# A change to a kernel

A Trainium2 kernel in raw Bass. Each change is traced through the code before it is run; then its result is given, and at the end why.

## The inputs

The reference program's inputs, by name, type and shape:

~~~text
L0_attn_x: float32 [4, 512, 128]
L0_attn_Wq: float32 [128, 128]
L0_attn_bq: float32 [128]
L0_attn_Wk: float32 [128, 128]
L0_attn_bk: float32 [128]
L0_attn_Wv: float32 [128, 256]
L0_attn_bv: float32 [256]
L0_attn_Wg: float32 [128, 256]
L0_attn_bg: float32 [256]
L0_attn_Wo: float32 [256, 128]
L0_attn_bo: float32 [128]
L0_ffn_wqkv: float32 [2, 128, 1536]
L0_ffn_q_scale: float32 [2, 64]
L0_ffn_k_scale: float32 [2, 64]
L0_ffn_wo: float32 [2, 512, 128]
L0_ffn_ln_g: float32 [2, 128]
L0_ffn_ln_b: float32 [2, 128]
L0_ffn_w1: float32 [2, 128, 682]
L0_ffn_b1: float32 [2, 682]
L0_ffn_w2: float32 [2, 341, 128]
L0_ffn_b2: float32 [2, 128]
L1_attn_Wk: float32 [128, 128]
L1_attn_Wq: float32 [128, 128]
L1_attn_Wv: float32 [128, 128]
L1_attn_Wo: float32 [128, 128]
L1_attn_bo: float32 [128]
L1_attn_kln_g: float32 [8]
L1_attn_kln_b: float32 [8]
L1_attn_qln_g: float32 [8]
L1_attn_qln_b: float32 [8]
L1_ffn_w1_w: float32 [512, 128]
L1_ffn_w1_s: float32 [512]
L1_ffn_w2_w: float32 [512, 128]
L1_ffn_w2_s: float32 [512]
L1_ffn_h1_w: float32 [512, 512]
L1_ffn_h1_s: float32 [512]
L1_ffn_h2_w: float32 [512, 512]
L1_ffn_h2_s: float32 [512]
L1_ffn_w3_w: float32 [128, 512]
L1_ffn_w3_s: float32 [128]
~~~

## The kernel

This version passes the check below. Parts that the changes do not touch are left out, as marked.

~~~python
from contextlib import ExitStack
import concourse.bass as bass
from concourse import mybir
ALU = mybir.AluOpType
ACT = mybir.ActivationFunctionType
F32 = mybir.dt.float32
F32R = mybir.dt.float32r
I32 = mybir.dt.int32
BF16 = mybir.dt.bfloat16
AX = mybir.AxisListType.X
P = 128
S = 512
NT = 4
G = 8
D = 128
H1, K1, V1 = 16, 8, 16
# ... lines 17 to 37 left out
CONSTS, CONSTS_WIDTH = offsets(
    [("ident", 128), ("rot1", 4 * S), ("headmask", 4), ("statemask", H1 * (V1 + 1)), ("chunkdecay", 1),
# ... lines 40 to 45 left out
def build(nc, x, wts, rows, consts, out):
    with ExitStack() as ctx:
# ... lines 48 to 89 left out
        VW = H1 * (V1 + 1)
# ... lines 91 to 97 left out
        v1 = a1["v"].rearrange("p (g h d) -> p g h d", g=G, h=H1)
        gate1 = a1["gate"].rearrange("p (g d) -> p g d", g=G)
        kM1 = a1["kM"].rearrange("p (g d) -> p g d", g=G)
        state = a1["state"].rearrange("p (b h d) -> p b h d", b=2, h=H1)
        on1 = a1["on"].rearrange("p (i h d) -> p i h d", i=2, h=H1)
        oE1 = a1["oE"].rearrange("p (i s) -> p i s", i=2)
        sq1 = a1["sq"].rearrange("p (h d) -> p h d", h=H1)
        cg1 = a1["cg"].rearrange("p (i h d) -> p i h d", i=2, h=H1)
        y1 = a1["y"].rearrange("p (i d) -> p i d", i=2)
# ... lines 107 to 109 left out
        grstd1 = a1["grstd"].rearrange("p (i d) -> p i d", i=2)
        qx1 = [a1[n].rearrange("p (c s) -> p c s", c=4) for n in ("qx", "scaled")]
        x_in = a1["PT"][:, 0:G * D].rearrange("p (g d) -> p g d", g=G)
        PT1 = a1["PT"].rearrange("p (i h d) -> p i h d", i=2, h=H1)
# ... lines 114 to 183 left out
        (pe_qk1, qk1_scaled, qkT_ready, pe_vg, gate_pre, gate_ready, pe_kM, kM_ready, ones_ready, pads1_ready,
         xb1_ready, qx_ready, pe_sc, PT1_ready, pe_o1, oE_ready, pe_back, pe_kv, state_ready, on_ready, gvar_ready,
         grstd_ready, cg_ready, y_ready, pe_yT, yT_ready, pe_wo1, z1_ready) = (counter(n) for n in (
             "pe_qk1", "qk1_scaled", "qkT_ready", "pe_vg", "gate_pre", "gate_ready", "pe_kM", "kM_ready",
             "ones_ready", "pads1_ready", "xb1_ready", "qx_ready", "pe_sc", "PT1_ready", "pe_o1", "oE_ready",
             "pe_back", "pe_kv", "state_ready", "on_ready", "gvar_ready", "grstd_ready", "cg_ready", "y_ready", "pe_yT", "yT_ready",
# ... lines 190 to 298 left out
        def _(pe):
# ... lines 300 to 307 left out
            def gathered(g):
                pe.wait_ge(y_ready, g + 1)
                bank = take(pe, ("yT", g), [(yT_ready, g + 1)], bank=BANK1["yT"])
                transposes(bank, [y1[:, g % 2, 0:P], y1[:, g % 2, P:2 * P]]).then_inc(pe_yT, 1)
# ... lines 312 to 319 left out
            def retention():
# ... lines 321 to 326 left out
                        pe.matmul(bank[:], w_("qk1")[:, kind * P:(kind + 1) * P], hT[:, b, 1:S + 1],
                                  start=True, stop=True).then_inc(pe_qk1, 1)
                def values_gates(b):
                    pe.wait_ge(centred1, CENTRED1)
                    for t in range(NT):
                        g = 4 * b + t
                        bank = take(pe, ("vg", g), [(gate_pre, g + 1)], bank=BANK1["vg"][g])
                        pe.matmul(bank[:], hT[:, b, tile(t)], w_("vg1"), start=True, stop=True).then_inc(pe_vg, 1)
                def key_tokens(b):
                    pe.wait_ge(qkT_ready, 2 * b + 2)
                    bank = take(pe, ("kM", b), [(kM_ready, b + 1)], bank=BANK1["kM"][b])
                    transposes(bank, [kT1[:, b, t * P:(t + 1) * P] for t in range(NT)]).then_inc(pe_kM, 1)
                def scores(g):
                    b, t = divmod(g, NT)
                    pe.wait_ge(qkT_ready, 2 * b + 2)
                    pe.wait_ge(qx_ready, b + 1)
                    for r in range(4):
                        bank = take(pe, ("sc", g, r), [(PT1_ready, 2 * g + r // 2 + 1)], bank=r)
                        rows = slice(32 * r, 32 * r + 32)
                        pe.matmul(bank[:].rearrange("p (c q) -> p c q", c=4), kT1[rows, b, t * P:(t + 1) * P],
                                  qx1[b][rows, :, t * P:(t + 1) * P], start=True, stop=True).then_inc(pe_sc, 1)
                def outputs(g):
                    b, t = divmod(g, NT)
                    bank = take(pe, ("oT1", g), [(oE_ready, g + 1)], bank=BANK1["oT1"])
                    if g == 0:
                        pe.wait_ge(ones_ready, 1)
                        pe.wait_ge(pads1_ready, 1)
                    if t:
                        pe.wait_ge(state_ready, 3 * b + t)
                        for r in range(4):
                            pe.matmul(bank[:, r * P:(r + 1) * P], state[:, b, 4 * r:4 * r + 4, :],
                                      qT1[:, b, t * P:(t + 1) * P], start=(r == 0), stop=False, skip_group_check=True)
                    for r in range(4):
                        pe.wait_ge(PT1_ready, 2 * g + r // 2 + 1)
                        for c in range(4):
                            mm = pe.matmul(bank[32 * c:32 * c + 32, r * P:(r + 1) * P], v1[:, g, 4 * r + c, :],
                                           PT1[:, g % 2, 4 * r + c, :], start=(t == 0 and r == 0), stop=(r == 3),
                                           skip_group_check=True)
                    mm.then_inc(pe_o1, 1)
                    if t < NT - 1:
                        bank = take(pe, ("kv", g), [(state_ready, 3 * b + t + 1)], bank=BANK1["kv"])
                        if t == 0:
                            pe.wait_ge(kM_ready, b + 1)
                        pe.matmul(bank[:, 0:VW].rearrange("p (h d) -> p h d", h=H1), kM1[:, g, :],
                                  v1[:, g, :, 0:V1 + 1], start=True, stop=True).then_inc(pe_kv, 1)
                def back(g):
                    bank = take(pe, ("o1", g), [(on_ready, g + 1)], bank=BANK1["o1"])
                    pe.wait_ge(oE_ready, g + 1)
                    transposes(bank, [oE1[:, g % 2, r * P:(r + 1) * P] for r in range(4)]).then_inc(pe_back, 1)
                for b in range(2):
                    features(b, b, x_first[b], 16, bank=BANK1["xT"][b], src=x_in)
                projected(0)
                values_gates(0)
                projected(1)
                key_tokens(0)
                scores(0)
                values_gates(1)
                key_tokens(1)
                for s in range(1, G + 1):
                    if s < G:
                        scores(s)
                    if s >= 3:
                        gathered(s - 3)
                    outputs(s - 1)
                    if s >= 3:
                        project_heads(s - 3)
                    back(s - 1)
            def window_layer(l):
                src = xM if l == 0 else xi
                def window_features(b):
                    i = 4 * l + b
                    bank = take(pe, ("hT", i), [(hT_ready, i + 1)], bank=BANK2["hT"])
                    if l == 0:
                        pe.wait_ge(xM_ready, NT * (b + 1))
                    else:
                        pe.wait_ge(xf_ready, NT * (b + 1))
                    transposes(bank, [src[:, 4 * b + j, :] for j in range(NT)]).then_inc(pe_hT, 1)
                for s in range(G + 5):
                    def project(n, j, name, done, until):
                        b, t = divmod(n % G, NT)
                        bank = take(pe, (name, n), [until], bank=BANK2[name])
                        pe.matmul(bank[:], hT[:, b, t * P:(t + 1) * P], w_(f"qkv2_{l}")[:, 512 * j:512 * j + 512],
                                  start=True, stop=True).then_inc(done, 1)
                    g = s
                    if g < G:
                        n = G * l + g
                        b, t = divmod(g, NT)
                        if g == 0:
                            window_features(0)
                        if t == 0:
                            pe.wait_ge(hT_ready, 4 * l + b + 1)
                        project(n, 0, "q", pe_q, (swapped_ready, 2 * n + 1))
                        project(n, 1, "k", pe_k, (swapped_ready, 2 * n + 2))
                        if n < 2:
                            gathered(G - 2 + n)
                        if n == G:
                            narrowed(0, 1)
                    g = s - 4
                    if 0 <= g < G:
                        n = G * l + g
                        pe.wait_ge(xa_ready, n + 1)
                        bank = take(pe, ("hs", n), [(hs_kept, n + 1)], bank=BANK2["hs"])
                        mm = pe.matmul(bank[:, 0:64], c_("shift"), xi[:, g, 64:P], start=True, stop=(g % NT == 0))
                        if g % NT:
                            mm = pe.matmul(bank[:, 0:64], c_("carry"), xi[:, g - 1, 64:P], start=False, stop=True)
                        mm.then_inc(pe_hs, 1)
                    g = s
                    if g < G:
                        n = G * l + g
                        project(n, 2, "v", pe_v, (vA_ready, n + 1))
                        if n < 2:
                            project_heads(G - 2 + n)
                        if g == SECOND_AT[l]:
                            window_features(1)
                    g = s - 1
                    if 0 <= g < G:
                        n = G * l + g
                        pe.wait_ge(qn_ready, n + 1)
                        bank = take(pe, ("kT", n), [(kk_ready, n + 1)], bank=BANK2["kT"])
                        transposes(bank, [qk2[:, g % 2, 512 + i * P:512 + (i + 1) * P] for i in range(4)])\
                            .then_inc(pe_kT, 1)
                        pe.wait_ge(q_ready, n + 1)
                        bank = take(pe, ("qT", n), [(qT_ready, n + 1)], bank=BANK2["qT"])
                        transposes(bank, [qk2[:, g % 2, i * P:(i + 1) * P] for i in range(4)]).then_inc(pe_qT, 1)
                    g = s - 3
                    if 0 <= g < G:
                        n = G * l + g
                        pe.wait_ge(o_ready, 2 * n + 2)
                        bank = take(pe, ("oT", n), [(oT_ready, n + 1)], bank=BANK2["oT"])
                        transposes(bank, [o2[:, g % 2, 2 * i:2 * i + 2, :].rearrange("p h d -> p (h d)")
                                          for i in range(4)]).then_inc(pe_oT, 1)
# ... lines 458 to 465 left out
                    if 0 <= g < G:
# ... lines 467 to 473 left out
                        for c in range(2):
                            bank = take(pe, ("S", n, c), [(P_ready, 2 * n + c + 1)], bank=BANK2["S"][c])
                            scores = bank[:].rearrange("p (h j) -> p h j", h=4)
                            if first == 0:
                                pe.matmul(scores, ident_bf[:], band_bf[:, 0:1, :].to_broadcast([P, 4, P]),
                                          start=True, stop=False, skip_group_check=True)
                            else:
                                rows = slice(64 * c, 64 * c + 64)
                                pe.matmul(scores, twin_bf[rows, :], band_bf[rows, 1:2, :].to_broadcast([64, 4, P]),
# ... lines 483 to 704 left out
                              start=True, stop=True).then_inc(done, 1)
            def mlp():
                def wide(name, src, have, done, until, b, ks):
                    pe.wait_ge(have, 4 * (b + 1))
                    for k in ks:
                        i = 4 * b + k
                        bank = take(pe, (name, i), [(until, i + 1)])
                        for c in range(4):
                            mm = pe.matmul(bank[:], w_(name)[:, 512 * c + k * P:512 * c + (k + 1) * P],
                                           src[:, b, c, :], start=(c == 0), stop=(c == 3))
                        mm.then_inc(done, 1)
                def narrow(b):
                    for t in range(NT):
                        g = NT * b + t
                        bank = take(pe, ("w3", g), [(out_ready, g + 1)])
                        pe.matmul(bank[:, 0:P], ident, xM[:, g, :], start=True, stop=False, skip_group_check=True)
                    pe.wait_ge(h2_ready, 4 * (b + 1))
                    pe.wait_ge(w3s_ready, 1)
                    for t in range(NT):
                        g = NT * b + t
                        for c in range(4):
                            mm = pe.matmul(held(("w3", g))[:, 0:P], h04[:, b, c, t * P:(t + 1) * P], w3s[:, c, :],
                                           start=False, stop=(c == 3), skip_group_check=True)
                        mm.then_inc(pe_w3, 1)
                wide("h1", h04, h0_ready, pe_h1, h1_ready, 0, range(0, 3))
                features(5, 1, xM_ready, 3 * G)
                wide("h1", h04, h0_ready, pe_h1, h1_ready, 0, range(3, 4))
                for k in range(4):
                    hidden(1, k)
                wide("h2", h14, h1_ready, pe_h2, h2_ready, 0, range(4))
                wide("h1", h04, h0_ready, pe_h1, h1_ready, 1, range(4))
                wide("h2", h14, h1_ready, pe_h2, h2_ready, 1, range(0, 2))
                narrow(0)
                wide("h2", h14, h1_ready, pe_h2, h2_ready, 1, range(2, 4))
                narrow(1)
            pe.wait_ge(consts_loaded[0], 16)
            with pe.Fori(0, 2) as it:
                pair_begin(pe, it)
                retention()
                pe.wait_ge(consts_loaded[2], 16)
                for l in range(2):
                    pe.wait_ge(loaded[2 + l], 16)
                    window_layer(l)
                    gelu_layer(l)
                causal()
                mlp()
                pair_end(pe)
        @block.vector
        def _(dve):
            steps = [0]
            def link(ins):
                steps[0] += 1
                ins.then_inc(dve_step, 1)
                dve.wait_ge(dve_step, steps[0])
            def norm_stats(k, parts):
                for i, part in enumerate(parts):
                    link(dve.bn_stats(stats[:, 6 * i:6 * i + 6], part))
                link(dve.bn_aggr(meanvar[:, k % 4, :], stats[:, 0:6 * len(parts)]))
                dve.tensor_scalar(vareps[:, k % 4:k % 4 + 1], meanvar[:, k % 4, 1:2], EPS, None, ALU.add)\
                    .then_inc(var_ready, 1)
            def norm_apply(k, dst, src):
# ... lines 766 to 779 stand in the diff
                if g >= 2:
                    dve.wait_ge(xM_ready, g - 1)
                dve.tensor_tensor(z1[:, g % 2, :], held(("wo1", g))[:, 0:P], xi[:, g, :], ALU.add)\
                    .then_inc(z1_ready, 1)
                dve.wait_ge(z1_ready, g + 1)
                norm_stats(LN1 + g, [z1[:, g % 2, :]])
            def retention_normed(g):
                k = LN1 + g
                dve.wait_ge(rstd_ready, k + 1)
                dve.tensor_scalar(a1["nm"][:, g % 2:g % 2 + 1], meanvar[:, k % 4, 0:1], rstd[:, k % 4:k % 4 + 1], -1.0,
                                  ALU.mult, ALU.mult).then_inc(nm1_ready, 1)
            def retention():
                dve.memset(v1[:, :, :, V1:V1 + 1], 1.0).then_inc(ones_ready, 1)
                dve.wait_ge(loaded[1], 16)
                dve.wait_ge(consts_loaded[1], 16)
                def projected(b):
                    for kind in range(4):
                        i = 4 * b + kind
                        if b:
                            dve.wait_ge(qkT_ready, kind // 2 + 1)
                        dve.wait_ge(pe_qk1, i + 1)
                        dve.scalar_tensor_tensor(out=scaled1[:, kind, :], in0=held(("qk1", i))[:],
                                                 scalar=w_("bqk1")[:, kind:kind + 1],
                                                 in1=c_("rot1")[:, kind * S:(kind + 1) * S],
                                                 op0=ALU.add, op1=ALU.mult).then_inc(qk1_scaled, 1)
                def values_gates(b):
                    for t in range(NT):
                        g = 4 * b + t
                        dve.wait_ge(pe_vg, g + 1)
                        dve.tensor_tensor(v1[:, g, :, 0:V1],
                                          held(("vg", g))[:, 0:256].rearrange("p (h d) -> p h d", h=H1),
                                          r_("bvg1")[:, 0:256].rearrange("p (h d) -> p h d", h=H1), ALU.add)
                        dve.tensor_tensor(gate1[:, g, :], held(("vg", g))[:, 256:512], r_("bvg1")[:, 256:512],
                                          ALU.add).then_inc(gate_pre, 1)
                def masked(g):
                    if g == 0:
                        dve.wait_ge(xb1_ready, 1)
                    if g >= 2:
                        dve.wait_ge(pe_o1, g - 1)
                    for c in range(2):
                        dve.wait_ge(pe_sc, 4 * g + 2 * c + 2)
                        dve.tensor_tensor(PT1[:, g % 2, 8 * c:8 * c + 8, :],
                                          banks[:, 1024 * c:1024 * c + 1024].rearrange("p (h j) -> p h j", h=8),
                                          c_("causal1").unsqueeze(1).to_broadcast([P, 8, P]), ALU.mult)\
                            .then_inc(PT1_ready, 1)
                def update_state(g):
                    b, t = divmod(g, NT)
                    dve.wait_ge(pe_kv, 3 * b + t + 1)
                    tmp = a1["statetmp"].rearrange("p (h d) -> p h d", h=H1)
                    kept = state[:, b, :, 0:V1 + 1]
                    fresh = held(("kv", g))[:, 0:VW].rearrange("p (h d) -> p h d", h=H1)
                    mask = c_("statemask").rearrange("p (h d) -> p h d", h=H1)
                    if t == 0:
                        dve.tensor_tensor(kept, fresh, mask, ALU.mult).then_inc(state_ready, 1)
                    else:
                        link(dve.tensor_tensor(tmp, fresh, mask, ALU.mult))
                        dve.wait_ge(pe_o1, g)
                        dve.scalar_tensor_tensor(out=kept, in0=kept, scalar=c_("chunkdecay"),
                                                 in1=tmp, op0=ALU.mult, op1=ALU.add).then_inc(state_ready, 1)
                def normalise(g):
                    o = held(("o1", g))[:].rearrange("p (h d) -> p h d", h=H1)
                    den = a1["den"].unsqueeze(2)
                    dve.wait_ge(pe_back, g + 1)
                    if g:
                        dve.wait_ge(gvar_ready, g)
                    total, minus = o[:, :, V1:V1 + 1], a1["ss"].unsqueeze(2)
                    link(dve.tensor_scalar(minus, total, -1.0, None, ALU.mult))
                    link(dve.scalar_tensor_tensor(out=den, in0=total, scalar=1.0, in1=minus, op0=ALU.max, op1=ALU.max))
                    link(dve.reciprocal(den, den))
                    if g >= 2:
# ... lines 850 to 857 stand in the diff
                        dve.wait_ge(grstd_ready, g - 1)
                    dve.tensor_scalar(gvar1[:, g % 2, :], a1["ss"], 1.0 / V1, EPS, ALU.mult, ALU.add)\
                        .then_inc(gvar_ready, 1)
                projected(0)
                values_gates(0)
                projected(1)
                masked(0)
                values_gates(1)
# ... lines 866 to 875 stand in the diff
            def gated_hidden(l, b, kb):
                i, K = 3 * (2 * l + b) + kb, KB[kb]
                dve.wait_ge(gel_ready, i + 1)
                dve.wait_ge(pe_wa, i + 1)
                dve.scalar_tensor_tensor(out=hh2[0:K, b, kb, :], in0=held(("wa", i))[0:K, :],
                                         scalar=w_(f"b1_{l}")[0:K, kb:kb + 1], in1=gel2[0:K, i % 2, :],
                                         op0=ALU.add, op1=ALU.mult).then_inc(hh_ready, 1)
            def window_layer(l):
                src = xM if l == 0 else xi
                if l == 0:
                    dve.wait_ge(tables_ready, 1)
                else:
                    centre_weights()
                first = LN2 + G * l
                def shifted_stats(g):
                    n = G * l + g
                    dve.wait_ge(pe_hs, n + 1)
                    if n >= 2:
                        dve.wait_ge(pe_hT, hn_seen(n - 2))
                    dve.tensor_copy(hn2[:, g % 2, 64:P], held(("hs", n))[:, 0:64]).then_inc(hs_kept, 1)
                    dve.wait_ge(hs_kept, n + 1)
                    dve.wait_ge(xa_ready, n + 1)
                    norm_stats(first + g, [xi[:, g, 0:64], hn2[:, g % 2, 64:P]])
                def shifted_mean(g):
                    k = first + g
                    dve.wait_ge(rstd_ready, k + 1)
                    dve.tensor_scalar(a2["nm"][:, g % 2:g % 2 + 1], meanvar[:, k % 4, 0:1], rstd[:, k % 4:k % 4 + 1], -1.0,
                                      ALU.mult, ALU.mult).then_inc(nm_ready, 1)
                def queries_rotated(n):
                    half = slice(0, 512)
                    dve.wait_ge(swapped_ready, 2 * n + 1)
                    dve.tensor_tensor(straight2[:, half], straight2[:, half], swapped2[:, half], ALU.add)\
                        .then_inc(q_rotated, 1)
                    dve.wait_ge(q_rotated, n + 1)
                    dve.wait_ge(rn_ready, n + 1)
                    dve.wait_ge(pe_qT, n - 1)
                    dve.tensor_tensor(qk2[:, n % 2, half].rearrange("p (h d) -> p h d", d=D2),
                                      straight2[:, half].rearrange("p (h d) -> p h d", d=D2),
                                      rn2[:, n % 2, 0:H2].unsqueeze(2).to_broadcast([P, H2, D2]), ALU.mult)\
                        .then_inc(q_ready, 1)
                for s in range(G + 5):
                    if s >= 5:
                        shifted_mean(s - 5)
                    if 4 <= s < G + 4:
                        shifted_stats(s - 4)
                    g = s
                    if g < G:
                        n = G * l + g
                        t = g % NT
                        if n < 3:
                            residual(G - 3 + n)
                        if n < 4:
                            retention_normed(G - 4 + n)
                        if n == G:
                            fed_forward(0, 1)
                        dve.wait_ge(sq_ready, 2 * n + 2)
                        link(dve.tensor_reduce(ss2[:, g % 2, :], sq2.rearrange("p (h d) -> p h d", d=D2),
                                               AX, ALU.add))
                        dve.tensor_scalar(ss2[:, g % 2, :], ss2[:, g % 2, :], 1e-24, None, ALU.max)\
                            .then_inc(ss_ready, 1)
                        if n:
                            dve.wait_ge(q_ready, n)
                            dve.wait_ge(qn_ready, n)
                        for i, name in enumerate("qk"):
                            raw = held((name, n))[:].rearrange("p (h d) -> p h d", h=H2)
                            plain = straight2[:, 512 * i:512 * i + 512].rearrange("p (h d) -> p h d", h=H2)
                            swap = swapped2[:, 512 * i:512 * i + 512].rearrange("p (h d) -> p h d", h=H2)
                            dve.tensor_tensor(plain, raw, table2[:, l, 0, t, i:i + 1, :].to_broadcast([P, H2, D2]),
                                              ALU.mult)
                            dve.tensor_tensor(swap[:, :, 0:32], raw[:, :, 32:64],
                                              table2[:, l, 1, t, i:i + 1, 0:32].to_broadcast([P, H2, 32]), ALU.mult)
# ... lines 947 to 954 stand in the diff
                            dve.wait_ge(rn_ready, n + 1)
                            dve.wait_ge(rot_ready, n + 1)
                            if n >= 2:
                                dve.wait_ge(pe_qT, n - 1)
                            for half, done in ((1, qn_ready), (0, q_ready)):
                                at = slice(512 * half, 512 * half + 512)
                                ins = dve.tensor_tensor(qk2[:, g % 2, at].rearrange("p (h d) -> p h d", d=D2),
                                                        straight2[:, at].rearrange("p (h d) -> p h d", d=D2),
                                                        rn2[:, g % 2, H2 * half:H2 * half + H2].unsqueeze(2)
                                                        .to_broadcast([P, H2, D2]), ALU.mult)
                                ins.then_inc(done, 1)
                            dve.sem_inc(q_rotated)
                    g = s - 1
                    if 0 <= g < G:
                        n = G * l + g
                        if n:
                            dve.wait_ge(P_ready, 2 * n)
                        for c in range(2):
                            dve.wait_ge(pe_S, 2 * n + c + 1)
                            scores = held(("S", n, c))[:].rearrange("p (h j) -> p h j", h=4)
                            dve.tensor_reduce(a2["nb"][:, 4 * c:4 * c + 4], scores, AX, ALU.max, negate=True)\
                                .then_inc(shift_ready, 1)
                    g = s - 3
                    if 0 <= g < G:
                        n = G * l + g
                        dve.wait_ge(pe_wo2, n + 1)
                        dve.tensor_tensor(xi[:, g, :], held(("wo2", n))[:, 0:P], src[:, g, :], ALU.add)\
                            .then_inc(xa_ready, 1)
                    g = s - 2
                    if 0 <= g < G:
                        n = G * l + g
                        if n >= 2:
                            dve.wait_ge(pe_oT, n - 1)
                        for c in range(2):
                            dve.wait_ge(pe_O, 2 * n + c + 1)
                            o = held(("O", n, c))[:, 0:260].rearrange("p (h d) -> p h d", h=4)
                            rs = a2["rs"][:, 4 * c:4 * c + 4].unsqueeze(2)
                            link(dve.reciprocal(rs, o[:, :, D2:D2 + 1]))
                            dve.tensor_tensor(o2[:, g % 2, 4 * c:4 * c + 4, :], o[:, :, 0:D2],
                                              rs.to_broadcast([P, 4, D2]), ALU.mult).then_inc(o_ready, 1)
                    if s == LAST_TILE:
                        queries_rotated(G * l + s)
                    if s >= G + 2:
                        gated_hidden(l, 0, s - G - 2)
            def gelu_layer(l):
                fed_forward(l, 0)
                gated_hidden(l, 1, 0)
                if l == 1:
                    fed_normed(NT - 1)
                for kb in range(1, 3):
                    gated_hidden(l, 1, kb)
            def fed_normed(g):
                norm_apply(LN2 + 2 * G + g, xM[:, g, :], xi[:, g, :]).then_inc(xM_ready, 1)
            def fed_forward(l, b):
                dve.wait_ge(xb2_ready, 2 * l + b + 1)
                for t in range(NT):
                    fed_tile(l, b, t)
            def fed_tile(l, b, t):
                g = NT * b + t
                n = G * l + g
                if side_by_side(l, b):
# ... lines 1016 to 1026 left out
            def centre_weights():
                qk = w_("qkv3")[:, 0:256].rearrange("p (h d) -> p h d", h=32)
                mean = a2["rn"].unsqueeze(2)
                link(dve.tensor_reduce(a2["rn"], qk, AX, ALU.add))
                link(dve.tensor_scalar(mean, mean, 1.0 / D3, None, ALU.mult))
                dve.tensor_tensor(qk, qk, mean.to_broadcast([P, 32, D3]), ALU.subtract).then_inc(centred3, 1)
            def causal():
                def stats3(g):
# ... lines 1035 to 1038 left out
                    link(dve.tensor_scalar(var3[:, g % NT, :], ss, 1.0 / D3, EPS, ALU.mult, ALU.add))
                def roots(begin, rounds):
                    v, y = a3["z"][:, 0:128], a3["rs"]
                    half, t = a3["z"][:, 128:256], a3["t"]
                    if begin:
                        link(dve.tensor_single_scalar(y.bitcast(I32), v.bitcast(I32), 1, ALU.arith_shift_right))
                        link(dve.tensor_scalar(y.bitcast(I32), y.bitcast(I32), -1.0, float(0x5F3759DF),
                                               ALU.mult, ALU.add))
                        link(dve.tensor_scalar(half, v, -0.5, None, ALU.mult))
                    for _ in range(rounds):
                        link(dve.tensor_tensor(t, y, y, ALU.mult))
                        link(dve.tensor_tensor(t, t, half, ALU.mult))
                        link(dve.scalar_tensor_tensor(out=y, in0=t, scalar=1.5, in1=y, op0=ALU.add, op1=ALU.mult))
                def scale(g):
                    dve.wait_ge(cen3_ready, g + 1 if g >= NT else SCALED_FIRST.index(g) + 1)
                    n, flat = cen3[:, g % NT], cen3[:, g % NT].rearrange("p h d -> p (h d)")
                    ins = dve.tensor_tensor(n, n, rs3[:, g % NT, :].unsqueeze(2).to_broadcast([P, 32, D3]), ALU.mult)
                    if g < 2:
                        link(ins)
                        link(dve.tensor_tensor(flat, flat, gb3[:, 0:256], ALU.mult))
# ... lines 1059 to 1077 left out
                def negated(u):
# ... lines 1079 to 1084 left out
                    link(dve.tensor_scalar(neg3[:].rearrange("p (t h) -> p t h", t=NT), mx, -1.0, None, ALU.mult))
                    dst = QS[:, 4 * b:4 * b + 4, 4 * quad:4 * quad + 4, :]
                    dve.tensor_copy(dst[:, :, :, 24], neg)
                    dve.scalar_tensor_tensor(out=dst[:, :, :, 25], in0=mx, scalar=-1.0, in1=neg,
                                             op0=ALU.mult, op1=ALU.subtract).then_inc(negmax_ready, 1)
                def weighted(u):
# ... lines 1091 to 1094 left out
                    dve.tensor_tensor(oN3[:, 4 * b:4 * b + 4, 4 * quad:4 * quad + 4, :], o[:, :, :, 0:D3],
                                      r3[:].unsqueeze(3).to_broadcast([P, NT, 4, D3]), ALU.mult)\
# ... lines 1097 to 1158 left out
            def hidden(i):
# ... lines 1160 to 1162 left out
                dve.scalar_tensor_tensor(out=h04[:, b, k, :], in0=held(("f2", i))[:],
                                         scalar=w_("s4")[:, 4 + k:5 + k], in1=silu4[:, i % 2, :],
                                         op0=ALU.mult, op1=ALU.mult).then_inc(h0_ready, 1)
# ... lines 1166 to 1177 left out
            def centre_values():
# ... lines 1179 to 1181 left out
                for v, mean in ((w_("vg1")[:, 0:256], a1["den"]), (r_("bvg1")[:, 0:256], a1["ss"])):
                    heads = v.rearrange("p (h d) -> p h d", h=H1)
                    dve.tensor_reduce(mean, heads, AX, ALU.add).then_inc(centred1, 1)
                    dve.wait_ge(centred1, done + 1)
                    dve.tensor_scalar(mean, mean, 1.0 / V1, None, ALU.mult).then_inc(centred1, 1)
                    dve.wait_ge(centred1, done + 2)
                    dve.tensor_tensor(heads, heads, mean.unsqueeze(2).to_broadcast([P, H1, V1]), ALU.subtract)\
# ... lines 1189 to 1206 left out
        def _(act):
# ... lines 1208 to 1212 left out
            def gathered(g):
                act.wait_ge(pe_yT, g + 1)
# ... lines 1215 to 1217 left out
            def retention_normed(g):
                act.wait_ge(nm1_ready, g + 1)
                act.activation(xM[:, g, :], z1[:, g % 2, :], ACT.Identity, bias=a1["nm"][:, g % 2:g % 2 + 1],
                               scale=rstd[:, (LN1 + g) % 4:(LN1 + g) % 4 + 1]).then_inc(xM_ready, 1)
            def retention():
# ... lines 1223 to 1244 left out
                for s in range(1, G + 1):
# ... lines 1246 to 1252 left out
                    if s >= 5:
                        retention_normed(s - 5)
# ... lines 1255 to 1258 left out
            def window_layer(l):
# ... lines 1260 to 1271 left out
                for s in range(G + 5):
# ... lines 1273 to 1275 left out
                    if g < G:
# ... lines 1277 to 1287 left out
                        if n < 4:
                            retention_normed(G - 4 + n)
# ... lines 1290 to 1481 left out
            with act.Fori(0, 2) as it:
                pair_begin(act, it)
                retention()
                for l in range(2):
                    act.wait_ge(loaded[2 + l], 16)
                    window_layer(l)
                    gelu_layer(l)
                causal()
                mlp()
                pair_end(act)
        @block.gpsimd
        def _(pool):
            def root(k):
                pool.wait_ge(var_ready, k + 1)
                pool.tensor_tensor(rstd[:, k % 4:k % 4 + 1], vareps[:, k % 4:k % 4 + 1], neghalf[:], ALU.pow)\
                    .then_inc(rstd_ready, 1)
            def tables():
                pool.wait_ge(consts_loaded[2], 16)
                pool.wait_ge(rows_loaded[1], 16)
                for dst, name in ((band_bf[:, 0, :], "band_first"), (band_bf[:, 1, :], "band"),
                                  (ident_bf[:], "ident")):
                    pool.tensor_copy(dst, c_(name))
                for cols in (slice(0, 64), slice(64, P)):
                    pool.tensor_tensor(twin_bf[:, cols], c_("ident")[:, 0:64], c_("ident")[:, 64:P], ALU.add)
                first, last = ROWS["g3"][0], ROWS["b3"][0] + 256
                pool.tensor_scalar(gb3[:], R[:, first:last], float(D) ** -0.25, None, ALU.mult)
                rot2 = c_("rot2").rearrange("p (k t d) -> p k t d", k=4, t=NT)
                for l in range(2):
                    gains = r_(f"qs{l}").rearrange("p (k d) -> p k d", k=4)
                    for k in range(4):
                        ins = pool.tensor_tensor(table2[:, l, k % 2, :, k // 2, :], rot2[:, k, :, :],
                                                gains[:, k:k + 1, :].to_broadcast([P, NT, D2]), ALU.mult)
                ins.then_inc(tables_ready, 1)
            def retention():
                pool.memset(v1[:, :, :, V1 + 1:32], 0.0)
                pool.memset(state[:, :, :, V1 + 1:32], 0.0)
                pool.drain().then_inc(pads1_ready, 1)
                for b in range(2):
                    pool.wait_ge(x_first[b], 16)
                for b in range(2):
                    if b:
                        pool.wait_ge(xi_free, 1)
                        pool.tensor_tensor(xi[:], x_in, r_("bo1").unsqueeze(1).to_broadcast([P, G, D]), ALU.add)\
                            .then_inc(xb1_ready, 1)
                    for side, dst in ((0, qT1), (1, kT1)):
                        pool.wait_ge(qk1_scaled, 4 * b + 2 * side + 2)
                        pool.tensor_tensor(dst[:, b, :], scaled1[:, 2 * side, :], scaled1[:, 2 * side + 1, :],
                                           ALU.add).then_inc(qkT_ready, 1)
                tables()
                for s in range(G):
                    g = s
                    if g == G - 1:
                        pads()
                    if g < G:
                        pool.wait_ge(on_ready, g + 1)
                        pool.wait_ge(gate_ready, g + 1)
                        if g >= 2:
                            pool.wait_ge(y_ready, g - 1)
                        pool.tensor_tensor(cg1[:, g % 2], on1[:, g % 2],
                                           gate1[:, g, :].rearrange("p (h d) -> p h d", h=H1), ALU.mult)\
                            .then_inc(cg_ready, 1)
# ... lines 1543 to 1548 stand in the diff
                pool.wait_ge(pe_o1, G)
                pool.memset(kk2[:, 0, :, 0:64], 0.0)
                pool.memset(vS2[:], 0.0)
                pool.drain().then_inc(settle, 1)
                pool.memset(vS2[:, :, :, D2:D2 + 1], 1.0)
                pool.memset(vA2[:, :, :, D2:D2 + 1], 1.0)
                pool.drain().then_inc(pads_ready, 1)
            def window_layer(l):
                for s in range(G + 4):
                    if l == 0 and s < 3:
                        root(LN1 + G - 3 + s)
                    if s >= 4:
                        root(LN2 + G * l + s - 4)
                    if s == G + 1:
                        half_biased(l, 0)
                        if l == 1:
                            blank_keys_queries()
                    if l == 1 and s == G + 2:
                        blank_values()
                    g = s
                    if g < G:
                        n = G * l + g
                        pool.wait_ge(ss_ready, n + 1)
                        pool.tensor_tensor(rn2[:, g % 2, :], ss2[:, g % 2, :], neghalf[:].to_broadcast([P, 16]),
                                           ALU.pow).then_inc(rn_ready, 1)
                        if g not in FIRST_TILES:
                            pool.wait_ge(rn_ready, n + 1)
                            for half, rotated, done, seen in ((1, rot_ready, qn_ready, pe_kT),
                                                              (0, q_rotated, q_ready, pe_qT)):
                                if g == LAST_TILE and half == 0:
                                    continue
                                at = slice(512 * half, 512 * half + 512)
                                pool.wait_ge(swapped_ready, 2 * n + 1 + half)
                                pool.tensor_tensor(straight2[:, at], straight2[:, at], swapped2[:, at], ALU.add)\
                                    .then_inc(rotated, 1)
                                pool.wait_ge(rotated, n + 1)
                                if n >= 2:
                                    pool.wait_ge(seen, n - 1)
                                pool.tensor_tensor(qk2[:, g % 2, at].rearrange("p (h d) -> p h d", d=D2),
                                                   straight2[:, at].rearrange("p (h d) -> p h d", d=D2),
                                                   rn2[:, g % 2, H2 * half:H2 * half + H2].unsqueeze(2)
                                                   .to_broadcast([P, H2, D2]), ALU.mult).then_inc(done, 1)
            def half_biased(l, b):
                half = slice(NT * b, NT * b + NT)
                pool.wait_ge(rows_loaded[1], 16)
                pool.wait_ge(pe_hs, G * l + NT * (b + 1))
                pool.wait_ge(hn_ready, G * l + NT * (b + 1))
                ins = pool.tensor_tensor(xi[:, half, :], xi[:, half, :],
                                         r_(f"b2_{l}").unsqueeze(1).to_broadcast([P, NT, D]), ALU.add)
                if l == 0:
                    ins.then_inc(xb2_ready, 1)
                else:
                    ins.then_inc(pool_step, 1)
                    pool.wait_ge(pool_step, b + 1)
                    pool.tensor_tensor(xi[:, half, :], xi[:, half, :], xM[:, half, :], ALU.add).then_inc(xb2_ready, 1)
            def blank_keys_queries():
                pool.wait_ge(pe_O, 4 * G)
                pool.memset(QS[:, :, :, 24:32], 0.0)
                pool.memset(KS[:, :, :, 24:26], 1.0)
                pool.memset(KS[:, :, :, 26:32], 0.0)
            def blank_values():
# ... lines 1610 to 1618 left out
            def causal():
                def affine(g):
                    pool.wait_ge(scaled3, g - 1)
                    flat = cen3[:, g % NT].rearrange("p h d -> p (h d)")
                    pool.tensor_tensor(flat, flat, gb3[:, 0:256], ALU.mult).then_inc(affine_step, 1)
# ... lines 1624 to 1638 left out
                pool.tensor_tensor(xi[:], xM[:], r_("bo3").unsqueeze(1).to_broadcast([P, G, D]), ALU.add)\
# ... lines 1640 to 1654 left out
            with pool.Fori(0, 2) as it:
# ... lines 1656 to 1663 left out
                pool.tensor_tensor(w3s, w_("w3").rearrange("p (c d) -> p c d", c=4),
                                   r_("s3").unsqueeze(1).to_broadcast([P, 4, D]), ALU.mult).then_inc(w3s_ready, 1)
# ... lines 1666 to 1669 left out
        def _(sp):
# ... lines 1671 to 1675 left out
            sp.dma_start(R[:, 0:ROW_CUTS[1]], rows[:, 0:ROW_CUTS[1]].to_broadcast([P, ROW_CUTS[1]]))\
# ... lines 1677 to 1683 left out
            sp.dma_start(R[:, ROW_CUTS[1]:], rows[:, ROW_CUTS[1]:].to_broadcast([P, ROWS_WIDTH - ROW_CUTS[1]]))\
# ... lines 1685 to 1733 left out
def _layout(inp):
# ... lines 1735 to 1780 left out
    gamma = 1.0 - 2.0 ** (-5.0 - np.arange(H1))
# ... lines 1782 to 1793 left out
    c["statemask"] = np.repeat(head[:, None] == np.arange(H1)[None, :], V1 + 1, axis=1) * chunk[:, None]
# ... lines 1795 to 1825 left out
~~~

## The check

Each version is built for the chip and then run in the instruction-level simulator with its race detector on. The run must end, and the outputs must be finite and agree with the reference within bounds. A version can fail by a data race, a semaphore race, a deadlock, NaN or inf, wrong values, a read of memory that it has not written, or a refusal by the build. The simulator fills memory that was never written with NaN and refuses most reads of bytes that still belong to an earlier tile.

## Change 1, to the kernel above

~~~diff
--- before.py
+++ after.py
@@ -766,14 +766,6 @@
                 dve.wait_ge(rstd_ready, k + 1)
                 return dve.tensor_scalar(dst, src, meanvar[:, k % 4, 0:1], rstd[:, k % 4:k % 4 + 1],
                                          ALU.subtract, ALU.mult)
-            def gated(g):
-                dve.wait_ge(grstd_ready, g + 1)
-                dve.wait_ge(cg_ready, g + 1)
-                if g >= 2:
-                    dve.wait_ge(pe_yT, g - 1)
-                dve.tensor_tensor(y1[:, g % 2, :].rearrange("p (h d) -> p h d", h=H1), cg1[:, g % 2],
-                                  grstd1[:, g % 2, :].unsqueeze(2).to_broadcast([P, H1, V1]), ALU.mult)\
-                    .then_inc(y_ready, 1)
             def residual(g):
                 dve.wait_ge(pe_wo1, g + 1)
                 dve.wait_ge(xb1_ready, 1)
@@ -850,8 +842,10 @@
                         dve.wait_ge(cg_ready, g - 1)
                     dve.tensor_tensor(on1[:, g % 2], o[:, :, 0:V1], den.to_broadcast([P, H1, V1]), ALU.mult)\
                         .then_inc(on_ready, 1)
-                    if g:
-                        gated(g - 1)
+                    if g >= 3:
+                        residual(g - 3)
+                    if g >= 4:
+                        retention_normed(g - 4)
                     dve.wait_ge(sq1_ready, g + 1)
                     link(dve.tensor_reduce(a1["ss"], sq1[:], AX, ALU.add))
                     if g >= 2:
@@ -866,10 +860,6 @@
                 for s in range(1, G + 1):
                     if s < G:
                         masked(s)
-                    if s >= 4:
-                        residual(s - 4)
-                    if s >= 5:
-                        retention_normed(s - 5)
                     if (s - 1) % NT < NT - 1:
                         update_state(s - 1)
                     normalise(s - 1)
@@ -947,8 +937,6 @@
                             dve.tensor_tensor(swap[:, :, 32:64], raw[:, :, 0:32],
                                               table2[:, l, 1, t, i:i + 1, 32:64].to_broadcast([P, H2, 32]),
                                               ALU.mult).then_inc(swapped_ready, 1)
-                        if n == 0:
-                            gated(G - 1)
                         if g in FIRST_TILES:
                             dve.wait_ge(swapped_ready, 2 * n + 2)
                             dve.tensor_tensor(straight2, straight2, swapped2, ALU.add).then_inc(rot_ready, 1)
@@ -1543,6 +1531,13 @@
                         pool.wait_ge(gvar_ready, g + 1)
                         pool.tensor_tensor(grstd1[:, g % 2, :], gvar1[:, g % 2, :],
                                            neghalf[:].to_broadcast([P, H1]), ALU.pow).then_inc(grstd_ready, 1)
+                        pool.wait_ge(grstd_ready, g + 1)
+                        pool.wait_ge(cg_ready, g + 1)
+                        if g >= 2:
+                            pool.wait_ge(pe_yT, g - 1)
+                        pool.tensor_tensor(y1[:, g % 2, :].rearrange("p (h d) -> p h d", h=H1), cg1[:, g % 2],
+                                           grstd1[:, g % 2, :].unsqueeze(2).to_broadcast([P, H1, V1]), ALU.mult)\
+                            .then_inc(y_ready, 1)
                     if s >= 3 and s - 3 < G:
                         root(LN1 + s - 3)
             def pads():
~~~

### Trace

1. Hunks in order.
 - a) The DVE helper `gated` is removed. It waited on grstd_ready, cg_ready and pe_yT, wrote y1 and incremented y_ready.
 - b) In `normalise(g)`, `gated(g-1)` gives way to `residual(g-3)` and `retention_normed(g-4)`. These touch z1, the ("wo1", g) bank, meanvar, stats, vareps, nm, z1_ready, var_ready and nm1_ready.
 - c) The same two calls leave the top of the DVE step, where they stood before `update_state`.
 - d) `gated(G-1)` leaves the first window tile.
 - e) The Pool loop gains the y1 product with its waits and the y_ready increment.

2. Coverage of y1. The old calls were gated(0..6) inside normalise(1..7), then gated(7) in the window. The Pool loop now runs g = 0..7, giving eight increments from one engine in order. PE waits `y_ready, g + 1`, and the last is 8. The counts match, and no DVE increment of y_ready remains in the printed code.

3. Operands of the Pool product. cg1, grstd1 and y1 are a1 views, which PE also reads as transpose inputs (y1), so they are SBUF and not PSUM. The multiply is an ordinary Pool op with the shape [P, 16, 16] that DVE used. It is legal.

4. Is Pool-to-Pool ordering present? grstd1 and cg1 were written by the preceding Pool instructions. The Trainium skill's GPSIMD page warns that consecutive Pool instructions are no barrier between cores. The new lines `pool.wait_ge(grstd_ready, g + 1)` and `pool.wait_ge(cg_ready, g + 1)` cover both inputs.

5. Slot reuse.
 - cg1[g % 2] is rewritten after `pool.wait_ge(y_ready, g - 1)`, so y(g-2) has finished reading it. At g = 2 the value is 1, which is y(0).
 - grstd1[g % 2] comes after the same wait.
 - y1[g % 2] is rewritten after `pe_yT, g - 1`: at g = 7 the value is 6, and gathered(5) sits in PE step 8, whose y_ready 6 is met by Pool g = 5. No cycle there.

6. Does y(7) now race with the window's buffers? DVE writes qk2 only after `rn_ready`, which Pool posts after y(7) and after the drains in pads or later waits. straight2 and swapped2 were already written before the old gated(7) read cg1 and grstd1, so they cannot overlay those inputs. The a2 layout is left out, so nothing beyond this is claimed.

7. Trip ranges of the moved calls. Before: residual(s-4) for s = 4..8 gives 0..4, and retention_normed(s-5) for s = 5..8 gives 0..3. After: residual(g-3) for g = 3..7 gives 0..4, and retention_normed(g-4) for g = 4..7 gives 0..3. The window continues with 5..7 and 4..7. No tile is lost or doubled.

8. What stands in front of the moved calls? normalise(g) begins with `dve.wait_ge(pe_back, g + 1)`. In DVE step s, g = s-1, so residual(s-4) now starts only after pe_back reaches s. Before the change residual(s-4) required only masked(s) and earlier work. The question is whether PE needs residual(s-4) before it can issue back(s-1).

9. PE order in step s is: scores(s), gathered(s-3), outputs(s-1), project_heads(s-3), back(s-1). residual(g) reads `held(("wo1", g))` and increments z1_ready, so z1_ready is what frees the wo1 bank. The body of project_heads and the BANK1 table are left out. The pattern of every printed `take` is a key with the semaphore value at which its reader is done, and a later take of that bank has to wait for that value.

10. Banks. Each `scores` uses banks 0 to 3 every step (`bank=r`). Four banks remain for oT1, kv, o1, yT and wo1. The first four of these keys are printed as single unindexed banks. Five kinds of tile in four banks means at least one shared bank, and yT with wo1 is the natural pair.

11. First trips.
 - s = 3: gathered(0), outputs(2), project_heads(0), back(2). This is the first use of wo1, with no earlier wo1 tile to free. DVE step 3 runs normalise(2), where g = 2 is below 3, so residual is not called. It completes.
 - s = 4: PE reaches gathered(1), then outputs(3), then project_heads(1). If wo1 has one bank, project_heads(1) must wait for z1_ready 1, the read of wo1(0). If the bank is shared with yT, gathered(1) already waits for it; if with kv or oT1, the wait falls on that key's next take, and an s = 3 kv or oT1 tile precedes project_heads(0).
 - DVE step 4: masked(4) passes, because PE issued scores(4) first. For s-1 = 3, `(s - 1) % NT < NT - 1` is false, so update_state is skipped. normalise(3) waits `pe_back, 4`.
 - pe_back 4 comes from back(3), issued on PE after project_heads(1). PE waits for z1_ready 1, which is posted by residual(0), after DVE's wait for pe_back 4.

12. Can another path break the ring? z1_ready is incremented only in `residual` in the printed DVE code, and its first call is now inside normalise(3). PE's queue is in program order for matmuls and waits, so back(3) cannot pass project_heads(1). Pool and ACT have no printed share in either increment. Could wo1 share with o1? Then back(s-1) would have needed residual(s-3), which the old code ran in DVE step s+1 behind normalise(s-1), and the passing version would have hung. The old order did not hang on the single-bank reading: residual(0) ran at the head of DVE step 4, needing only pe_wo1 1 from PE step 3 and xb1_ready.

13. Escape route: if project_heads alternated between two banks, project_heads(1) would not need residual(0), and residual(s-5) would be enough. The unseen line decides this; with five kinds of tile in four banks and the other four fixed, alternation is less likely.

14. ACT's place in the order. ACT retention_normed(s-5) now waits for nm1_ready posted after pe_back s. That needs oE_ready s, whose evacuation is among the left-out ACT lines. If it stood after retention_normed, a second ring would form at s = 5. The lines are not shown, and s = 4 comes earlier anyway.

15. Weighing. The Pool product is well guarded by its own waits. The moved residual is the weak place: it sits behind `pe_back, g + 1`, while PE most probably cannot reach back(3) until z1_ready 1 frees the wo1 bank. This ring would be met on every schedule in the first loop trip, before any output exists. The forecast is a hang, with the unseen bank table as the remaining doubt.

Verdict before the run: it deadlocks (chance of passing: 24 in 100).

### Result

The version deadlocked.

~~~text
DeadlockException: Deadlock detected!
simulate(): machine quiescent with 5 timeline(s) still parked — deadlock:
  Core 0: DVE waits for PE, PE waits for DVE.
  The program has branches, so an instruction said to be still to come may never run.
  Core 0: DVE is stuck at I-3515 (EventSemaphore, just before kernel.py:838): pe_back (Sem145) is 3 and must be >= 4. PE I-167 (Matmult, kernel.py:302) adds 1 on each pass of its loop, and PE is stuck in that loop at I-307; 7 more instructions would add to it.
  Core 0: PE is stuck at I-307 (EventSemaphore, just before kernel.py:317): z1_ready (Sem156) is 0 and must be >= 1. DVE I-3526 (TensorTensor, kernel.py:774) would add 1, but comes 7 instructions after I-3515, where DVE is stuck; 7 more instructions would add to it.
  Core 0: SP is stuck at I-6780 (EventSemaphore, just before kernel.py:1693): pads_ready (Sem157) is 0 and must be >= 1. PL I-6311 (Drain, just before kernel.py:1528) would add 1, but comes 29 instructions after I-6259, where PL is stuck.
  Core 0: ACT is stuck at I-5118 (EventSemaphore, just before kernel.py:1246): on_ready (Sem148) is 3 and must be >= 4. DVE I-3456 (TensorTensor, kernel.py:843) adds 1 on each pass of its loop, and DVE is stuck in that loop at I-3515; 7 more instructions would add to it.
  Core 0: PL is stuck at I-6259 (EventSemaphore, just before kernel.py:1528): on_ready (Sem148) is 3 and must be >= 4. DVE I-3456 (TensorTensor, kernel.py:843) adds 1 on each pass of its loop, and DVE is stuck in that loop at I-3515; 7 more instructions would add to it.
~~~

## Trying a fix

Step 11 found it: DVE I-3515, parked on pe_back 4 (it has 3), is normalise(3); PE I-307, parked on z1_ready 1 (it has 0), is likely project_heads(1); I-3526 is residual(0), seven instructions too late. Residual must precede both update_state and that wait.

~~~diff
--- before.py
+++ after.py
@@ -843,8 +843,4 @@
                     dve.tensor_tensor(on1[:, g % 2], o[:, :, 0:V1], den.to_broadcast([P, H1, V1]), ALU.mult)\
                         .then_inc(on_ready, 1)
-                    if g >= 3:
-                        residual(g - 3)
-                    if g >= 4:
-                        retention_normed(g - 4)
                     dve.wait_ge(sq1_ready, g + 1)
                     link(dve.tensor_reduce(a1["ss"], sq1[:], AX, ALU.add))
@@ -861,4 +857,8 @@
                     if s < G:
                         masked(s)
+                    if s >= 4:
+                        residual(s - 4)
+                    if s >= 5:
+                        retention_normed(s - 5)
                     if (s - 1) % NT < NT - 1:
                         update_state(s - 1)
~~~

In DVE step 4, residual(0) needs pe_wo1 1 from PE step 3 and posts z1_ready 1 before pe_back 4 is awaited, so PE reaches back(3). The trips stay 0..4 and 0..3, and Pool keeps the y1 product with its waits. The risk is a hidden race of y(7) with window buffers whose layout is left out; Pool posts rn_ready only after it, which guards qk2. A pass is likelier. Chance of passing: 80 in 100.

The patched version passed the check.

The run confirms that this deadlock is cured, in the simulator only, since the patched version was not run on a chip. "Residual must precede both update_state and that wait" is too strong: `update_state` is skipped in step 4, its order is a guess at left-out `BANK1`, and PE's order was another place to try. The patch gives up both moved calls; the Pool product stays. It is the only difference between the patched version and the kernel before the change, so the passing run tested it alone.

## Why change 1 failed

An engine must not put the call that frees a bank behind a signal that its partner posts only after retaking that bank. The rule comes from the code and the message. Before the change, residual(0) ran after masked(4) and before normalise(3), so it did not need back(3). The Trainium skill's page on debugging hangs lists unsatisfiable semaphore waits as a cause, so a chip would hang too (not run).

The trace in hindsight. The forecast before the first run was right. Step 11 decided it, with step 12 closing the ring.

Step 10 is false at "Each `scores` uses banks 0 to 3 every step": `if s < G:` omits step 8. Its "Five kinds of tile in four banks" is a guess, since `BANK1` is left out and nothing printed places oT1, kv, o1 and yT outside banks 0 to 3. For wo1 itself the guess is sound: in the kernel before the change and in the patched version masked(4) stands before residual(0) and waits for scores(4), which could not take a bank that still held ("wo1", 0). Its "natural pair" of yT and wo1 is also a guess. PE stopped past the lines of `gathered`, so such sharing is unlikely.

Step 11 is false in one branch, at "if with kv or oT1, the wait falls on that key's next take": `outputs(3)` has t = 3 and takes no kv bank, so a bank shared with kv would have left the wait to `project_heads(1)`. Steps 9, 11 and 13 rested on unseen lines. The failing run bears out the single bank for wo1: PE already needed the first `z1_ready` in step 4, which two alternating banks would not ask for. The second ring doubted in step 14 was not reached in the failing run, because the first one came earlier, and the patched version takes the moved DVE calls back.

To carry over. When a call that frees a PSUM bank moves behind another wait on the same engine, check whether the producer must retake that bank before it can post the increment waited for. Write both engines' orders for the first step in which the bank is reused.
